# A change to a kernel

A Trainium2 kernel in raw Bass. Each change is traced through the code before it is run; then its result is given, and at the end why.

## The inputs

The reference program's inputs, by name, type and shape:

~~~text
L0_attn_hidden_states: float32 [4, 256, 512]
L0_attn_Wqkv: float32 [512, 544]
L0_attn_Wo: float32 [512, 512]
L0_ffn_qweight_gu: uint32 [64, 2752]
L0_ffn_qzeros_gu: uint32 [4, 344]
L0_ffn_scales_gu: float32 [4, 2752]
L0_ffn_g_idx_gu: int32 [512]
L0_ffn_qweight_down: uint32 [172, 512]
L0_ffn_qzeros_down: uint32 [10, 64]
L0_ffn_scales_down: float32 [10, 512]
L0_ffn_g_idx_down: int32 [1376]
~~~

## The kernel

This version passes the check below. Parts that the changes do not touch are left out, as marked.

~~~python
from contextlib import ExitStack
import numpy as np
import concourse.bass as bass
from concourse import mybir
F32 = mybir.dt.float32
F32R = mybir.dt.float32r
BF16 = mybir.dt.bfloat16
I32 = mybir.dt.int32
U32 = mybir.dt.uint32
ALU = mybir.AluOpType
ACT = mybir.ActivationFunctionType
AX_X = mybir.AxisListType.X
P = 128
EPS = 1e-5
def alibi_slopes(n):
    cp2 = 2 ** int(np.floor(np.log2(n)))
    base = 2.0 ** (-2.0 ** (-(np.log2(cp2) - 3)))
    return [float(np.float32(v)) for v in base ** np.arange(1, n + 1, dtype=np.float64)]
class Steps:
    def __init__(self, eng, sem, base=0):
        self.eng, self.sem, self.base, self.n = eng, sem, base, 0
    def did(self, ins):
        ins.then_inc(self.sem, 1)
        self.n += 1
    def wait(self):
        self.eng.wait_ge(self.sem, self.base + self.n)
def macaron_block(nc, x_in, w_qkv, w_o, qw_gu, qz_gu, sc_gu, gi_gu, qw_d, qz_d, sc_d, gi_d, out):
    B, S, D = x_in.shape
    T = B * S
    HD = (w_qkv.shape[1] - D) // 2
    NH = D // HD
    F = qw_d.shape[0] * 8
    G_GU, G_D = sc_gu.shape[0], sc_d.shape[0]
    TT = T // P
    KT = D // P
    NJ = (F + P - 1) // P
    HALF = 4 * P
    NHALF = T // HALF
    JA = 3
    FA, FB = JA * P, F - JA * P
    NG = NH // 4
    SLOPES = alibi_slopes(NH)
    RC = 2 * F + D
    KC = D + F
    EARLY = 2 * P
    assert (D, HD, S, TT % 4, NHALF) == (512, 16, 2 * P, 0, 2)
    def jw(j):
        return min(P, F - j * P)
    x_tiles = x_in.rearrange("b (t p) d -> (b t) p d", p=P)
    out_tiles = out.rearrange("b (t p) d -> (b t) p d", p=P)
    spill = nc.dram_tensor("gate_up_tail", (P, 2 * KT * 2 * FB), F32, kind="Internal").ap()
    at = [(nc.sbuf_base + 31) // 32 * 32]
    def place(name, shape, dt, size):
        t = nc.alloc_sbuf_tensor_at(name, shape, dt, offset=at[0])
        n = int(np.prod(shape[1:])) * size
        at[0] += (n + 31) // 32 * 32
        return t
# ... lines 58 to 75 left out
    dq_at = at[0]
    table = place("table", [P, RC], BF16, 2)
    onehot = place("onehot", [P, KC], BF16, 2)
    raw = place("raw", [P, 4, 512], I32, 4)
# ... lines 80 to 88 left out
    sraw = place("sraw", [P, RC], F32, 4)
    zint = place("zint", [P, RC], I32, 4)
    zraw = place("zraw", [P, RC // 8], I32, 4)
    gint = place("gint", [P, KC], I32, 4)
    gflt = place("gflt", [P, KC], F32, 4)
    assert at[0] <= top
    at[0] = dq_at
# ... lines 96 to 110 left out
    inv16 = place("inv16", [P, 2, 8, HD], F32, 4)
    assert at[0] <= top, (at[0], top)
    assert top <= nc.sbuf_usable_end, (top, nc.sbuf_usable_end)
    ctx = ExitStack()
    with ctx:
        bank = [ctx.enter_context(nc.psum_tensor(f"bank{n}", [P, 512], F32)) for n in range(8)]
        acc = bank[0:4]
        gate_ps, up_ps, z_ps, s_ps = bank[4], bank[5], bank[6], bank[7]
        def sem(name):
            return ctx.enter_context(nc.semaphore(name))
        x_in_s = [sem(f"x_loaded{n}") for n in range(5)]
        z_in = sem("zeros_loaded")
        gi_in = sem("groups_loaded")
        sa_in = sem("scales_early_loaded")
        sb_in = sem("scales_rest_loaded")
        raw_in = [sem(f"raw_loaded{n}") for n in range(4)]
        aw_in = sem("attn_weights_loaded")
        zeroed = sem("load_buffers_zeroed")
        zeroed_a = sem("early_scales_zeroed")
        consts = sem("consts_ready")
        rows_ok = sem("row_numbers_ready")
        pool_step = sem("pool_step")
        dve_step = sem("dve_step")
        z_unpacked = sem("zeros_unpacked")
        z_tab = sem("zeros_in_table")
        s_early = sem("early_scales_in_table")
        s_conv = sem("scale_part_converted")
        s_sub = sem("scale_rest_computed")
        oh_gu = sem("onehot_gate_up_ready")
        oh_d = sem("onehot_down_ready")
# ... lines 141 to 182 left out
        NC = 3 * NJ
        LAST = NG * B - 1
        early_gu = slice(0, EARLY)
        strips = vp[:, :, :, :].rearrange("p b k (h n) -> p b k h n", n=64 + HD)
        def tile_no(kind, s, t):
            return {"ffn": 4 * s + t + (8 if s >= 2 else 0), "attn": 8 + 2 * s + t}[kind]
        def chunk(c):
            if c < 2:
                return 0, c
            if c == NC - 1:
                return NJ - 1, 2
            j, kind = divmod(c - 2, 3)
            return (j, 2) if kind == 2 else (j + 1, kind)
        chunk_no = {chunk(c): c for c in range(NC)}
        def w_gu(part, kt, gu, j):
            if j < JA:
                return w_a[:, part, kt, gu, j * P:(j + 1) * P]
            return w_b[:, part, kt, gu, (j - JA) * P:(j - JA) * P + jw(j)]
        def dq_dst(part, c):
            j, kind = chunk(c)
            if kind == 2:
                return w_d[0:jw(j), part, j, :]
            if j < JA:
                return w_a[:, part, 2 * kind:2 * kind + 2, :, j * P:(j + 1) * P]
            return w_b[:, part, 2 * kind:2 * kind + 2, :, (j - JA) * P:(j - JA) * P + jw(j)]
        def chunk_of(buf, c):
            j, kind = chunk(c)
            if kind == 2:
                return buf[0:jw(j), 0:D]
            return buf[:, 0:4 * jw(j)].rearrange("p (k g n) -> p k g n", k=2, g=2)
        def gu_cols(t, cols):
            return t[:, 0:2 * F].rearrange("p (g n) -> p g n", g=2)[:, :, cols]
        @block.sync
        def _(sp):
            def load_raw(c):
                j, kind = chunk(c)
                if c >= 4:
                    sp.wait_ge(dq_mul, c - 3)
                if kind == 2:
                    src = bass.AP(qw_d.tensor, j * (P // 8) * D, [[D, jw(j) // 8], [0, 8], [1, D]])
                    sp.dma_start(raw[0:jw(j), c % 4, :], src).then_inc(raw_in[c % 4], 16)
                    return
                for k in range(2):
                    for g in range(2):
                        row0 = (2 * kind + k) * (P // 8)
                        src = bass.AP(qw_gu.tensor, row0 * 2 * F + g * F + j * P,
                                      [[2 * F, P // 8], [0, 8], [1, jw(j)]])
                        n = (2 * k + g) * jw(j)
                        sp.dma_start(raw[:, c % 4, n:n + jw(j)], src).then_inc(raw_in[c % 4], 16)
            for t in range(4):
                sp.dma_start(x[:, t, :], x_tiles[t]).then_inc(x_in_s[t], 16)
            sp.dma_start(gint[:, D:KC], bass.AP(gi_d.tensor, 0, [[0, P], [1, F]])).then_inc(gi_in, 16)
            for c in range(3):
                load_raw(c)
            for t in range(4, TT):
                sp.dma_start(x[:, t, :], x_tiles[t]).then_inc(x_in_s[4], 16)
            for c in range(3, NC):
                load_raw(c)
            sp.wait_ge(w_lo, NC)
            qkv_rows = w_qkv.rearrange("(k p) n -> p k n", p=P)
            sp.dma_start(wqkv[:, :, 0:D], qkv_rows[:, :, 0:D]).then_inc(aw_in, 16)
            sp.dma_start(wqkv[:, :, D + 8 * HD:D + 9 * HD], qkv_rows[:, :, D + HD:D + 2 * HD])\
                .then_inc(aw_in, 16)
            for k in range(KT):
                src = qkv_rows[:, k, D:D + HD].unsqueeze(1).to_broadcast([P, 8, HD])
                sp.dma_start(wqkv[:, k, D:D + 8 * HD].rearrange("p (c n) -> p c n", c=8), src)\
                    .then_inc(aw_in, 16)
            sp.dma_start(wo[:, :, :], w_o.rearrange("(k p) n -> p k n", p=P)).then_inc(aw_in, 16)
            tail = w_b[:, :, :, :, :].bitcast(F32).rearrange("p a k g n -> p (a k g n)")
            sp.dma_start(spill, tail).then_inc(spilled, 16)
            sp.wait_ge(spilled, 16)
            sp.wait_ge(a_pv, LAST + 1)
            sp.wait_ge(a_norm, LAST + 1)
            sp.dma_start(tail, spill).then_inc(refilled, 16)
            sp.wait_ge(refilled, 16)
            for t in range(TT):
                sp.wait_ge(x_upd, TT + t + 1)
                sp.dma_start(out_tiles[t], x[:, t, :]).then_inc(stored, 16)
            sp.wait_ge(stored, 16 * TT)
        @block.gpsimd
        def _(pool):
            st = Steps(pool, pool_step)
            st.did(nc.gpsimd.iota(pid[:, 0:1], [[0, 1]], base=0, channel_multiplier=1))
            nc.gpsimd.memset(zraw[:, :], 0).then_inc(zeroed, 1)
            nc.gpsimd.memset(gu_cols(sraw, slice(EARLY, F)), 0.0).then_inc(zeroed, 1)
            st.did(nc.gpsimd.memset(ident[:, :], 0.0))
            st.did(nc.gpsimd.iota(dist[:, 0, :], [[1, P]], base=0, channel_multiplier=-1,
                                  allow_small_or_imprecise_dtypes=True))
            st.did(nc.gpsimd.iota(dist[:, 1:3, :], [[P, 2], [1, P]], base=-P, channel_multiplier=-1,
                                  allow_small_or_imprecise_dtypes=True))
            st.wait()
            nc.gpsimd.affine_select(out=ident[:, :], in_=ident[:, :], compare_op=ALU.not_equal, fill=1.0,
                                    base=0, pattern=[[-1, P]], channel_multiplier=1).then_inc(consts, 1)
            for n in (0, 2):
                nc.gpsimd.affine_select(out=dist[:, n, :], in_=dist[:, n, :], compare_op=ALU.is_ge,
                                        fill=-1e33, base=0, pattern=[[-1, P]],
                                        channel_multiplier=1).then_inc(consts, 1)
            pool.wait_ge(gi_in, 32)
            pool.wait_ge(rows_ok, 1)
            gi, gf = gint[:, D:KC], gflt[:, D:KC]
            st.did(nc.gpsimd.tensor_scalar(gf.bitcast(I32), gi, 0.0, float(G_D), ALU.is_lt, ALU.mult))
            st.wait()
            st.did(nc.gpsimd.tensor_tensor(gi, gf.bitcast(I32), gi, ALU.add))
            st.wait()
            st.did(nc.gpsimd.tensor_scalar(gf, gi, float(G_D - 1), 0.0, ALU.min, ALU.max))
            st.wait()
            nc.gpsimd.tensor_scalar(onehot[:, D:KC], gf, row32[:, :], None, ALU.is_equal).then_inc(oh_d, 1)
            for c in range(NC):
                pool.wait_ge(w_hi, c + 1)
                nc.gpsimd.tensor_tensor(dq_dst(1, c), chunk_of(wf[:, c % 2, :], c),
                                        dq_dst(0, c).bitcast(F32), ALU.subtract).then_inc(w_lo, 1)
            pool.wait_ge(spilled, 16)
            pool.wait_ge(up_ok, 2 * NJ)
            nc.gpsimd.memset(vp[:, :, :, :], 0.0).then_inc(vp_set, 1)
        @block.scalar
        def _(act):
            act.dma_start(gint[:, 0:D], bass.AP(gi_gu.tensor, 0, [[0, P], [1, D]])).then_inc(gi_in, 16)
            act.wait_ge(zeroed, 1)
            act.dma_start(zraw[96:96 + G_GU, 0:F // 4], qz_gu).then_inc(z_in, 16)
            act.dma_start(zraw[96:96 + G_D, F // 4:RC // 8], qz_d).then_inc(z_in, 16)
            act.wait_ge(zeroed_a, 2)
            gu3 = sc_gu.rearrange("r (g n) -> r g n", g=2)
            for r in range(3):
                act.dma_start(gu_cols(sraw[32 * r:32 * r + G_GU, :], early_gu), gu3[:, :, early_gu])\
                    .then_inc(sa_in, 16)
                act.dma_start(sraw[32 * r:32 * r + G_D, 2 * F:RC], sc_d).then_inc(sa_in, 16)
            act.wait_ge(zeroed, 2)
            for r in range(3):
                act.dma_start(gu_cols(sraw[32 * r:32 * r + G_GU, :], slice(EARLY, F)),
                              gu3[:, :, EARLY:F]).then_inc(sb_in, 16)
            act.wait_ge(z_unpacked, 8)
            nc.scalar.copy(gu_cols(table[96:128, :], early_gu), gu_cols(zint[96:128, :], early_gu))\
                .then_inc(z_tab, 1)
            nc.scalar.copy(table[96:128, 2 * F:RC], zint[96:128, 2 * F:RC]).then_inc(z_tab, 1)
            def xt_high(s, t):
                act.wait_ge(tr_ok, tile_no("ffn", s, t) + 1)
                src = bank[6 + t % 2][:, :].rearrange("p (k n) -> p k n", k=KT)
                nc.scalar.copy(xt[:, 0, :, t * P:(t + 1) * P], src).then_inc(xt_hi, 1)
            def dq_high(c):
                act.wait_ge(dq_mul, c + 1)
                nc.scalar.copy(dq_dst(0, c), chunk_of(wf[:, c % 2, :], c)).then_inc(w_hi, 1)
            def silu(s, j):
                n = NJ * s + j
                act.wait_ge(gate_ok, n + 1)
                if n >= 2:
                    act.wait_ge(h_ok, n - 1)
                nc.scalar.activation(sil[0:jw(j), n % 2, :], gate_ps[0:jw(j), :], ACT.Silu)\
                    .then_inc(sil_ok, 1)
            def h_high(s, j):
                n = NJ * s + j
                act.wait_ge(h_ok, n + 1)
                if n >= 2:
                    act.wait_ge(down_ok, n - 1)
                nc.scalar.copy(hs[0:jw(j), n % 2, 0, :], hf[0:jw(j), n % 2, :]).then_inc(h_hi, 1)
            def x_copy(b):
                for t in range(2):
                    act.wait_ge(tr_ok, tile_no("attn", b, t) + 1)
                    nc.scalar.copy(xa[:, :, t * P:(t + 1) * P],
                                   bank[6 + t][:, :].rearrange("p (k n) -> p k n", k=KT)).then_inc(a_xt, 1)
            def k_high(b):
                act.wait_ge(a_kv, b + 1)
                for h in range(4):
                    nc.scalar.activation(kp[:, b % 2, 0, h, :], bank[6][:, 0:S], ACT.Copy,
                                         scale=headmask[:, h:h + 1]).then_inc(a_khi, 1)
            def q_high(b, i):
                act.wait_ge(a_q, 2 * b + i + 1)
                for g in range(4 * i, 4 * i + 4):
                    src = bank[7 - i][64 * (g % 2):64 * (g % 2) + 64, (g // 2 % 2) * S:(g // 2 % 2 + 1) * S]
                    nc.scalar.activation(qp[0:64, b % 2, g, :], src, ACT.Copy, scale=HD ** -0.5)\
                        .then_inc(a_qhi, 1)
            def scale_rest(r):
                rows = 96 - 32 * r
                if r == 0:
                    act.wait_ge(sb_in, 48)
                else:
                    act.wait_ge(s_sub, r)
                nc.scalar.copy(gu_cols(table[0:rows, :], slice(EARLY, F)),
                               gu_cols(sraw[0:rows, :], slice(EARLY, F))).then_inc(s_conv, 1)
            for t in range(4):
                xt_high(0, t)
            nc.scalar.copy(gu_cols(table[96:128, :], slice(EARLY, F)),
                           gu_cols(zint[96:128, :], slice(EARLY, F))).then_inc(z_tab, 1)
            scale_rest(0)
            dq_high(0)
            dq_high(1)
            for j in range(NJ):
                dq_high(3 * j + 2)
                silu(0, j)
                if j + 1 < NJ:
                    dq_high(3 * j + 3)
                if j == 0:
                    scale_rest(1)
                h_high(0, j)
                if j + 1 < NJ:
                    dq_high(3 * j + 4)
                if j == 0:
                    scale_rest(2)
            for t in range(4):
                xt_high(1, t)
            for j in range(NJ):
                silu(1, j)
                h_high(1, j)
                if j == 6:
                    act.wait_ge(w_lo, NC)
                    x_copy(0)
            act.wait_ge(spilled, 16)
            k_high(0)
            q_high(0, 0)
            q_high(0, 1)
            def exps(n):
                act.wait_ge(a_max, n + 1)
                g, u = divmod(n, 3)
                if u == 0 and g >= 2:
                    act.wait_ge(a_inv, g - 1)
                heads, w, first = (4, P, 0) if u == 0 else (2, S, 2 + 2 * u)
                for h in range(heads):
                    r = sc[:, n % 4, h * w:(h + 1) * w]
                    ins = nc.scalar.activation(r, r, ACT.Exp, bias=nmax[:, n % 4, h:h + 1],
                                               accum_out=sums[:, g % 2, first + h:first + h + 1])
                ins.then_inc(a_exp, 1)
            def exp_t(n):
                g, u = divmod(n, 3)
                act.wait_ge(a_pt, n + 1)
                heads = pt[:, g % 2, :].rearrange("p (h n) -> p h n", h=4)
                if u == 0:
                    dst, src = heads[:, :, 0:P], bank[2 + n % 2][:, :].rearrange("p (h n) -> p h n", h=4)
                else:
                    dst = heads[:, 2 * u - 2:2 * u, P:3 * P]
                    src = bank[2 + n % 2][:, :].rearrange("p (h n) -> p h n", h=2)
                nc.scalar.copy(dst, src).then_inc(a_ptc, 1)
            def between(m):
                b, g = divmod(m, NG)
                if b + 1 < B:
                    if g == 1:
                        x_copy(b + 1)
                    if g == 3:
                        k_high(b + 1)
                    if g in (4, 5):
                        q_high(b + 1, g - 4)
                elif g in (4, 5):
                    xt_high(2, 2 * g - 8)
                    xt_high(2, 2 * g - 7)
            def rden_copy(g):
                act.wait_ge(a_pv, g + 1)
                if g >= 2:
                    act.wait_ge(a_norm, g - 1)
                nc.scalar.copy(rden[0:64, g % 2, :], bank[4 + g % 2][0:64, S:2 * S]).then_inc(a_rden, 1)
            for n in range(3):
                exps(n)
# ... lines 432 to 451 left out
        def _(dve):
            st = Steps(dve, dve_step)
            def moments(tiles):
                for t in tiles:
                    st.did(nc.vector.bn_stats(stats[:, t % 4, :], x[:, t, :]))
                st.wait()
                for t in tiles:
                    st.did(nc.vector.bn_aggr(mv[:, t, :], stats[:, t % 4, :]))
            def rstd_seed(half):
                a, u, y = nwt[:, 0, :], nwt[:, 1, :], rstd[:, 4 * half:4 * half + 4]
                st.wait()
                st.did(nc.vector.tensor_scalar(a, mv[:, 4 * half:4 * half + 4, 1], EPS, None, ALU.add))
                st.wait()
                st.did(nc.vector.tensor_scalar(u.bitcast(I32), a.bitcast(I32), 1, None,
                                               ALU.logical_shift_right))
                st.wait()
                st.did(nc.vector.tensor_scalar(y.bitcast(I32), u.bitcast(I32), -1.0, float(0x5f3759df),
                                               ALU.mult, ALU.add))
                st.did(nc.vector.tensor_scalar(a, a, -0.5, None, ALU.mult))
            def rstd_step(half):
                a, u, y = nwt[:, 0, :], nwt[:, 1, :], rstd[:, 4 * half:4 * half + 4]
                st.wait()
                st.did(nc.vector.tensor_tensor(u, y, y, ALU.mult))
                st.wait()
                st.did(nc.vector.tensor_tensor(u, u, a, ALU.mult))
                st.wait()
                st.did(nc.vector.scalar_tensor_tensor(out=y, in0=u, scalar=1.5, in1=y, op0=ALU.add,
                                                      op1=ALU.mult))
            def rstds(half):
                rstd_seed(half)
                for _ in range(3):
                    rstd_step(half)
                st.wait()
            def xn_tile(n, tile):
                if n >= 2:
                    dve.wait_ge(tr_ok, n - 1)
                nc.vector.tensor_scalar(xn[:, n % 2, :], x[:, tile, :], mv[:, tile, 0:1],
                                        rstd[:, tile:tile + 1], ALU.subtract, ALU.mult).then_inc(xn_ok, 1)
            def xt_low(s, t):
                dve.wait_ge(xt_hi, 4 * s + t + 1)
                src = bank[6 + t % 2][:, :].rearrange("p (k n) -> p k n", k=KT)
                nc.vector.tensor_tensor(xt[:, 1, :, t * P:(t + 1) * P], src,
                                        xt[:, 0, :, t * P:(t + 1) * P].bitcast(F32), ALU.subtract)\
                    .then_inc(xt_lo, 1)
            def ffn_xn(s, t):
                xn_tile(tile_no("ffn", s, t), 4 * (s % 2) + t)
            def dequant(c):
                j, kind = chunk(c)
                dve.wait_ge(raw_in[c % 4], sum(16 if chunk(k)[1] == 2 else 64
                                               for k in range(c % 4, c + 1, 4)))
                rows = jw(j) if kind == 2 else P
                flat = raw[0:rows, c % 4, 0:(D if kind == 2 else 4 * jw(j))]
                st.did(nc.vector.tensor_scalar(flat, flat, shifts[0:rows, :], 15,
                                               ALU.logical_shift_right, ALU.bitwise_and))
                if c >= 2:
                    dve.wait_ge(w_lo, c - 1)
                dve.wait_ge(dq_bc, c + 1)
                st.wait()
                w = chunk_of(wf[:, c % 2, :], c)
                st.did(nc.vector.scalar_tensor_tensor(out=w, in0=chunk_of(raw[:, c % 4, :], c), scalar=1.0,
                                                      in1=chunk_of(z_ps, c), op0=ALU.subtract,
                                                      op1=ALU.subtract))
                st.wait()
                nc.vector.tensor_tensor(w, w, chunk_of(s_ps, c), ALU.mult).then_inc(dq_mul, 1)
            def h_mul(s, j):
                n = NJ * s + j
                dve.wait_ge(up_ok, n + 1)
                dve.wait_ge(sil_ok, n + 1)
                if n >= 2:
                    dve.wait_ge(h_hi, n - 1)
                nc.vector.tensor_tensor(hf[0:jw(j), n % 2, :], sil[0:jw(j), n % 2, :],
                                        up_ps[0:jw(j), :], ALU.mult).then_inc(h_ok, 1)
            def h_low(s, j):
                n = NJ * s + j
                dve.wait_ge(h_hi, n + 1)
                nc.vector.tensor_tensor(hs[0:jw(j), n % 2, 1, :], hf[0:jw(j), n % 2, :],
                                        hs[0:jw(j), n % 2, 0, :].bitcast(F32), ALU.subtract)\
                    .then_inc(h_lo, 1)
            def ffn_out(s):
                dve.wait_ge(down_ok, NJ * (s + 1))
                for t in range(4):
                    r = x[:, 4 * (s % 2) + t, :]
                    nc.vector.scalar_tensor_tensor(out=r, in0=acc[t][:, :], scalar=0.5, in1=r,
                                                   op0=ALU.mult, op1=ALU.add).then_inc(x_upd, 1)
            nc.vector.memset(gu_cols(sraw[0:96, :], early_gu), 0.0).then_inc(zeroed_a, 1)
            nc.vector.memset(sraw[0:96, 2 * F:RC], 0.0).then_inc(zeroed_a, 1)
            dve.wait_ge(pool_step, 1)
            st.did(nc.vector.tensor_scalar(shifts[:, :], pid[:, 0:1], 7, 2, ALU.bitwise_and,
                                           ALU.logical_shift_left))
            st.did(nc.vector.tensor_scalar(pid[:, 1:2], pid[:, 0:1], 31, None, ALU.bitwise_and))
            st.did(nc.vector.tensor_scalar(pid[:, 2:3], pid[:, 0:1], 63, 4, ALU.bitwise_and,
                                           ALU.logical_shift_right))
            st.wait()
            nc.vector.tensor_copy(row32[:, :], pid[:, 1:2]).then_inc(rows_ok, 1)
            st.did(nc.vector.tensor_copy(hsel[:, :], pid[:, 2:3]))
            st.wait()
            for h in range(4):
                st.did(nc.vector.tensor_scalar(headmask[:, h:h + 1], hsel[:, :], float(h), None,
                                               ALU.is_equal))
            for t in range(4):
                dve.wait_ge(x_in_s[t], 16)
                st.did(nc.vector.bn_stats(stats[:, t, :], x[:, t, :]))
            st.wait()
            for t in range(4):
                st.did(nc.vector.bn_aggr(mv[:, t, :], stats[:, t, :]))
            dve.wait_ge(z_in, 32)
            z = zint[96:128, :].rearrange("p (w e) -> p w e", e=8)
            for e in range(8):
                nc.vector.tensor_scalar(z[:, :, e], zraw[96:128, :], 4 * e, 15,
                                        ALU.logical_shift_right, ALU.bitwise_and).then_inc(z_unpacked, 1)
            rstds(0)
            ffn_xn(0, 0)
            ffn_xn(0, 1)
            dve.wait_ge(gi_in, 32)
            gi, gf = gint[:, 0:D], gflt[:, 0:D]
            dve.wait_ge(rows_ok, 1)
            st.did(nc.vector.tensor_scalar(gf, gi, 0.0, float(G_GU), ALU.is_lt, ALU.mult))
            st.wait()
            st.did(nc.vector.tensor_tensor(gf, gf, gi, ALU.add))
            st.wait()
            st.did(nc.vector.tensor_scalar(gf, gf, float(G_GU - 1), 0.0, ALU.min, ALU.max))
            st.wait()
            nc.vector.tensor_scalar(onehot[:, 0:D], gf, row32[:, :], None, ALU.is_equal).then_inc(oh_gu, 1)
            for t in range(2):
                xt_low(0, t)
                ffn_xn(0, t + 2)
            dve.wait_ge(sa_in, 96)
            for rows in (96, 64, 32):
                for cols in (lambda t: gu_cols(t, early_gu), lambda t: t[:, 2 * F:RC]):
                    ins = nc.vector.tensor_copy(cols(table[0:rows, :]), cols(sraw[0:rows, :]))
                    if rows == 32:
                        ins.then_inc(s_early, 1)
                    else:
                        st.did(ins)
                if rows > 32:
                    st.wait()
                    for cols in (lambda t: gu_cols(t, early_gu), lambda t: t[:, 2 * F:RC]):
                        st.did(nc.vector.tensor_tensor(cols(sraw[0:rows - 32, :]), cols(sraw[0:rows - 32, :]),
                                                       cols(table[0:rows - 32, :]), ALU.subtract))
                    st.wait()
            for t in range(2, 4):
                xt_low(0, t)
            dequant(0)
            dequant(1)
            def scale_remainder(r):
                dve.wait_ge(s_conv, r + 1)
                rows = 64 - 32 * r
                cols = gu_cols(sraw[0:rows, :], slice(EARLY, F))
                nc.vector.tensor_tensor(cols, cols, gu_cols(table[0:rows, :], slice(EARLY, F)),
                                        ALU.subtract).then_inc(s_sub, 1)
            for t in range(4):
                dve.wait_ge(x_in_s[4], 64)
            for j in range(NJ):
                dequant(3 * j + 2)
                if j + 1 < NJ:
                    dequant(3 * j + 3)
                if j == 0:
                    scale_remainder(0)
                h_mul(0, j)
                if j + 1 < NJ:
                    dequant(3 * j + 4)
                if j == 0:
                    scale_remainder(1)
                h_low(0, j)
                if j == NJ - 3:
                    moments(range(4, 6))
                if j == NJ - 2:
                    moments(range(6, 8))
                    rstds(1)
                    ffn_xn(1, 0)
                    ffn_xn(1, 1)
            for t in range(4):
                xt_low(1, t)
                if t < 2:
                    ffn_xn(1, t + 2)
            ffn_out(0)
            for j in range(NJ):
                h_mul(1, j)
                h_low(1, j)
                if j == 2:
                    dve.wait_ge(x_upd, 4)
                    moments(range(4))
                if j == 3:
                    rstds(0)
                    for t in range(2):
                        xn_tile(tile_no("attn", 0, t), t)
            def k_low(b):
                if b == 0:
                    dve.wait_ge(vp_set, 1)
                dve.wait_ge(a_khi, 4 * b + 4)
                for kt in range(2):
                    v4 = bank[6][:, S + kt * HD * 4:S + (kt + 1) * HD * 4].rearrange("p (h n) -> p h n", h=4)
                    nc.vector.tensor_copy(strips[:, b % 2, kt, :, 0:HD], v4).then_inc(a_vp, 1)
                for h in range(4):
                    nc.vector.scalar_tensor_tensor(out=kp[:, b % 2, 1, h, :], in0=bank[6][:, 0:S],
                                                   scalar=headmask[:, h:h + 1],
                                                   in1=kp[:, b % 2, 0, h, :].bitcast(F32),
                                                   op0=ALU.mult, op1=ALU.subtract).then_inc(a_klo, 1)
            def q_low(b, i):
                dve.wait_ge(a_qhi, NG * b + 4 * i + 4)
                for g in range(4 * i, 4 * i + 4):
                    src = bank[7 - i][64 * (g % 2):64 * (g % 2) + 64, (g // 2 % 2) * S:(g // 2 % 2 + 1) * S]
                    nc.vector.scalar_tensor_tensor(out=qp[64:128, b % 2, g, :], in0=src, scalar=HD ** -0.5,
                                                   in1=qp[0:64, b % 2, g, :].bitcast(F32),
                                                   op0=ALU.mult, op1=ALU.subtract).then_inc(a_qlo, 1)
            def attn_out(b, t):
                dve.wait_ge(a_y, 2 * b + t + 1)
                r = x[:, 2 * b + t, :]
                nc.vector.tensor_tensor(r, bank[7 - t][:, :], r, ALU.add).then_inc(a_x, 1)
# ... lines 661 to 664 left out
            def unit(n):
                return (4, P) if n % 3 == 0 else (2, S)
            def biased(n):
# ... lines 668 to 673 left out
                for h in range(heads):
                    slope = SLOPES[4 * (g % NG) + (h if u == 0 else 2 * u - 2 + h)]
                    ins = nc.vector.scalar_tensor_tensor(
                        out=sc[:, n % 4, h * w:(h + 1) * w], in0=d, scalar=slope,
                        in1=bank[n % 2][:, h * w:(h + 1) * w], op0=ALU.mult, op1=ALU.add)
                ins.then_inc(a_sb, 1)
            def maxima(n):
                heads, w = unit(n)
                dve.wait_ge(a_sb, n + 1)
                nc.vector.tensor_reduce(nmax[:, n % 4, 0:heads],
                                        sc[:, n % 4, :].rearrange("p (h n) -> p h n", h=heads),
                                        AX_X, ALU.max, negate=True).then_inc(a_max, 1)
            def inverses(g):
                dve.wait_ge(a_exp, 3 * g + 3)
                nc.vector.reciprocal(inv[:, g % 2, :], sums[:, g % 2, :]).then_inc(a_inv, 1)
            def inverse_copies(g):
                dve.wait_ge(a_inv, g + 1)
                if g >= 2:
                    dve.wait_ge(a_pv, g - 1)
                nc.vector.tensor_copy(inv16[:, g % 2, :, :],
                                      inv[:, g % 2, :].unsqueeze(2).to_broadcast([P, 8, HD]))\
                    .then_inc(a_inv16, 1)
            def normalise(g):
                o, b = bank[4 + g % 2], g // NG
                dve.wait_ge(a_rden, g + 1)
                r = 64 * (g % 2)
                nc.vector.tensor_tensor(at_t[r:r + 64, b % 2, g % NG // 2, :], o[0:64, 0:S],
                                        rden[0:64, g % 2, :], ALU.mult).then_inc(a_norm, 1)
            def between(m):
# ... lines 703 to 711 left out
                if b + 2 < B and g == 7:
                    st.wait()
                    for t in range(2):
                        xn_tile(tile_no("attn", b + 2, t), 2 * b + 4 + t)
# ... lines 716 to 727 left out
                else:
# ... lines 729 to 731 left out
                    if g in (2, 4):
                        st.wait()
                        ffn_xn(2, g - 2)
                        ffn_xn(2, g - 1)
# ... lines 736 to 787 left out
        def _(pe):
            def transposes(n, ps):
                pe.wait_ge(xn_ok, n + 1)
                for k in range(KT):
                    ins = nc.tensor.transpose(ps[:, k * P:(k + 1) * P], xn[:, n % 2, k * P:(k + 1) * P],
                                              ident[:, :])
                ins.then_inc(tr_ok, 1)
            def ffn_transposes(s, t):
                if t >= 2:
                    pe.wait_ge(xt_lo, 4 * s + t - 1)
                transposes(tile_no("ffn", s, t), bank[6 + t % 2])
            def broadcasts(c):
# ... lines 800 to 802 left out
                if c == chunk_no[EARLY // P, 0]:
                    pe.wait_ge(s_conv, 3)
                    pe.wait_ge(z_tab, 3)
                if c >= 1:
                    pe.wait_ge(dq_mul, c)
                for ps, lo, hi in ((z_ps, 96, 128), (s_ps, 0, 96)):
# ... lines 809 to 811 left out
                    else:
                        for k in range(2):
                            kt = 2 * kind + k
                            ins = nc.tensor.matmul(
                                ps[:, 2 * k * jw(j):2 * (k + 1) * jw(j)].rearrange("p (g n) -> p g n", g=2),
                                onehot[lo:hi, kt * P:(kt + 1) * P],
                                gu_cols(table[lo:hi, :], slice(j * P, j * P + jw(j))), start=True, stop=True)
                ins.then_inc(dq_bc, 1)
            PARTS = ((0, 0), (1, 0), (0, 1))
            def gate_up(s, j, gu):
# ... lines 822 to 829 left out
                if n >= 1:
                    pe.wait_ge(*((sil_ok, n) if gu == 0 else (h_ok, n)))
                ps = (gate_ps, up_ps)[gu]
                for k in range(KT):
# ... lines 834 to 836 left out
                    for q, (a, b) in enumerate(PARTS):
                        ins = nc.tensor.matmul(ps[0:jw(j), :], w_gu(a, k, gu, j), xt[:, b, k, :],
                                               start=(k == 0 and q == 0), stop=(k == KT - 1 and q == 2))
                ins.then_inc((gate_ok, up_ok)[gu], 1)
            def down(s, j):
                n = NJ * s + j
# ... lines 843 to 849 left out
                for t in range(4):
                    for q, (a, b) in enumerate(PARTS):
                        ins = nc.tensor.matmul(acc[t][:, :], hs[0:jw(j), n % 2, a, t * P:(t + 1) * P],
                                               w_d[0:jw(j), b, j, :],
                                               start=(j == 0 and q == 0), stop=(j == NJ - 1 and q == 2))
                ins.then_inc(down_ok, 1)
            def project_k(b):
                pe.wait_ge(a_xt, 2 * b + 2)
                if b == 0:
                    pe.wait_ge(aw_in, 16 * (KT + 3))
                for k in range(KT):
                    nc.tensor.matmul(bank[6][:, 0:S], wqkv[:, k, D:D + 8 * HD], xa[:, k, :], start=(k == 0),
                                     stop=(k == KT - 1))
            def project_v(kt):
                for k in range(KT):
                    v_cols = wqkv[:, k, D + 8 * HD:D + 9 * HD].unsqueeze(1).to_broadcast([P, 4, HD])
                    o = bank[6][:, S + kt * 4 * HD:S + (kt + 1) * 4 * HD].rearrange("p (h n) -> p h n", h=4)
                    ins = nc.tensor.matmul(o, xa[:, k, kt * P:(kt + 1) * P], v_cols,
                                           start=(k == 0), stop=(k == KT - 1))
                if kt == 1:
                    ins.then_inc(a_kv, 1)
            def project_q(b, i, steps):
                if i == 1 and steps[0] == 0:
                    pe.wait_ge(a_klo, 4 * b + 4)
                    pe.wait_ge(a_vp, 2 * b + 2)
                for n in steps:
                    m, k = divmod(n, KT)
                    ins = nc.tensor.matmul(bank[7 - i][:, m * S:(m + 1) * S],
                                           wqkv[:, k, (2 * i + m) * P:(2 * i + m + 1) * P], xa[:, k, :],
                                           start=(k == 0), stop=(k == KT - 1))
                if steps[-1] == 2 * KT - 1:
                    ins.then_inc(a_q, 1)
            def scores(n):
                g, u = divmod(n, 3)
# ... lines 884 to 892 left out
                for part in range(2):
# ... lines 894 to 897 left out
                    ins = nc.tensor.matmul(bank[n % 2][:, :].rearrange("p (h n) -> p h n", h=k.shape[1]),
                                           q, k, start=(part == 0), stop=(part == 1))
                ins.then_inc(a_s, 1)
            def exp_transposes(n):
                pe.wait_ge(a_exp, n + 1)
                if n >= 2:
                    pe.wait_ge(a_ptc, n - 1)
                for i in range(4):
                    ins = nc.tensor.transpose(bank[2 + n % 2][:, i * P:(i + 1) * P],
                                              sc[:, n % 4, i * P:(i + 1) * P], ident[:, :])
                ins.then_inc(a_pt, 1)
            def weighted_values(g, heads):
                b = g // NG
                if heads[0] == 0:
                    if g % NG == 0:
                        pe.wait_ge(a_vp, 2 * b + 2)
                    if g >= 2:
                        pe.wait_ge(a_norm, g - 1)
                pe.wait_ge(a_ptc, 3 * g + (3 if heads[-1] >= 2 else 2))
                o = bank[4 + g % 2]
                for h in heads:
# ... lines 919 to 924 left out
                if heads[-1] == 3:
                    pe.wait_ge(a_inv16, g + 1)
                    for t in range(2):
                        src = inv16[:, g % 2, 4 * t:4 * t + 4, :].rearrange("p h n -> p (h n)")
                        ins = nc.tensor.transpose(o[0:64, S + t * P:S + (t + 1) * P], src, ident[:, :])
                    ins.then_inc(a_pv, 1)
            def project_out(b, t, steps):
                pe.wait_ge(a_norm, NG * (b + 1))
                for k in steps:
                    ins = nc.tensor.matmul(bank[7 - t][:, :], at_t[:, b % 2, k, t * P:(t + 1) * P],
                                           wo[:, k, :], start=(k == 0), stop=(k == KT - 1))
                if steps[-1] == KT - 1:
                    ins.then_inc(a_y, 1)
            def extra(m, u):
                b, g = divmod(m, NG)
# ... lines 940 to 975 left out
            for j in range(NJ):
# ... lines 977 to 983 left out
                else:
                    pe.wait_ge(dq_mul, NC)
                    ffn_transposes(1, 0)
                    ffn_transposes(1, 1)
# ... lines 988 to 1041 left out
_INS = ["L0_attn_hidden_states", "L0_attn_Wqkv", "L0_attn_Wo", "L0_ffn_qweight_gu", "L0_ffn_qzeros_gu",
        "L0_ffn_scales_gu", "L0_ffn_g_idx_gu", "L0_ffn_qweight_down", "L0_ffn_qzeros_down",
        "L0_ffn_scales_down", "L0_ffn_g_idx_down"]
def kernel(**inputs):
# ... lines 1046 to 1049 left out
    for name in _INS:
# ... lines 1051 to 1054 left out
        args.append(nc.dram_tensor(f"in_{name}", a.shape, mybir.dt.from_np(a.dtype), kind="ExternalInput").ap())
    shape = inputs["L0_attn_hidden_states"].shape
    out = nc.dram_tensor("out", shape, F32, kind="ExternalOutput").ap()
# ... lines 1058 to 1061 left out
~~~

## The check

Each version is built for the chip and then run in the instruction-level simulator with its race detector on. The run must end, and the outputs must be finite and agree with the reference within bounds. A version can fail by a data race, a semaphore race, a deadlock, NaN or inf, wrong values, a read of memory that it has not written, or a refusal by the build. The simulator fills memory that was never written with NaN and refuses most reads of bytes that still belong to an earlier tile.

## Change 1, to the kernel above

~~~diff
--- before.py
+++ after.py
@@ -42,7 +42,7 @@
     SLOPES = alibi_slopes(NH)
     RC = 2 * F + D
     KC = D + F
-    EARLY = 2 * P
+    EARLY = 3 * P
     assert (D, HD, S, TT % 4, NHALF) == (512, 16, 2 * P, 0, 2)
     def jw(j):
         return min(P, F - j * P)
@@ -120,7 +120,8 @@
             return ctx.enter_context(nc.semaphore(name))
         x_in_s = [sem(f"x_loaded{n}") for n in range(5)]
         z_in = sem("zeros_loaded")
-        gi_in = sem("groups_loaded")
+        gi_in = sem("gate_up_groups_loaded")
+        gi_d_in = sem("down_groups_loaded")
         sa_in = sem("scales_early_loaded")
         sb_in = sem("scales_rest_loaded")
         raw_in = [sem(f"raw_loaded{n}") for n in range(4)]
@@ -231,12 +232,14 @@
                         sp.dma_start(raw[:, c % 4, n:n + jw(j)], src).then_inc(raw_in[c % 4], 16)
             for t in range(4):
                 sp.dma_start(x[:, t, :], x_tiles[t]).then_inc(x_in_s[t], 16)
-            sp.dma_start(gint[:, D:KC], bass.AP(gi_d.tensor, 0, [[0, P], [1, F]])).then_inc(gi_in, 16)
-            for c in range(3):
+            for c in range(2):
+                load_raw(c)
+            sp.dma_start(gint[:, D:KC], bass.AP(gi_d.tensor, 0, [[0, P], [1, F]])).then_inc(gi_d_in, 16)
+            for c in range(2, 4):
                 load_raw(c)
             for t in range(4, TT):
                 sp.dma_start(x[:, t, :], x_tiles[t]).then_inc(x_in_s[4], 16)
-            for c in range(3, NC):
+            for c in range(4, NC):
                 load_raw(c)
             sp.wait_ge(w_lo, NC)
             qkv_rows = w_qkv.rearrange("(k p) n -> p k n", p=P)
@@ -264,7 +267,7 @@
             st = Steps(pool, pool_step)
             st.did(nc.gpsimd.iota(pid[:, 0:1], [[0, 1]], base=0, channel_multiplier=1))
             nc.gpsimd.memset(zraw[:, :], 0).then_inc(zeroed, 1)
-            nc.gpsimd.memset(gu_cols(sraw, slice(EARLY, F)), 0.0).then_inc(zeroed, 1)
+            nc.gpsimd.memset(gu_cols(sraw[0:32, :], slice(EARLY, F)), 0.0).then_inc(zeroed, 1)
             st.did(nc.gpsimd.memset(ident[:, :], 0.0))
             st.did(nc.gpsimd.iota(dist[:, 0, :], [[1, P]], base=0, channel_multiplier=-1,
                                   allow_small_or_imprecise_dtypes=True))
@@ -277,7 +280,7 @@
                 nc.gpsimd.affine_select(out=dist[:, n, :], in_=dist[:, n, :], compare_op=ALU.is_ge,
                                         fill=-1e33, base=0, pattern=[[-1, P]],
                                         channel_multiplier=1).then_inc(consts, 1)
-            pool.wait_ge(gi_in, 32)
+            pool.wait_ge(gi_d_in, 16)
             pool.wait_ge(rows_ok, 1)
             gi, gf = gint[:, D:KC], gflt[:, D:KC]
             st.did(nc.gpsimd.tensor_scalar(gf.bitcast(I32), gi, 0.0, float(G_D), ALU.is_lt, ALU.mult))
@@ -296,20 +299,16 @@
             nc.gpsimd.memset(vp[:, :, :, :], 0.0).then_inc(vp_set, 1)
         @block.scalar
         def _(act):
-            act.dma_start(gint[:, 0:D], bass.AP(gi_gu.tensor, 0, [[0, P], [1, D]])).then_inc(gi_in, 16)
             act.wait_ge(zeroed, 1)
             act.dma_start(zraw[96:96 + G_GU, 0:F // 4], qz_gu).then_inc(z_in, 16)
             act.dma_start(zraw[96:96 + G_D, F // 4:RC // 8], qz_d).then_inc(z_in, 16)
+            act.dma_start(gint[:, 0:D], bass.AP(gi_gu.tensor, 0, [[0, P], [1, D]])).then_inc(gi_in, 16)
             act.wait_ge(zeroed_a, 2)
             gu3 = sc_gu.rearrange("r (g n) -> r g n", g=2)
-            for r in range(3):
-                act.dma_start(gu_cols(sraw[32 * r:32 * r + G_GU, :], early_gu), gu3[:, :, early_gu])\
-                    .then_inc(sa_in, 16)
-                act.dma_start(sraw[32 * r:32 * r + G_D, 2 * F:RC], sc_d).then_inc(sa_in, 16)
+            act.dma_start(gu_cols(sraw[0:G_GU, :], early_gu), gu3[:, :, early_gu]).then_inc(sa_in, 16)
+            act.dma_start(sraw[0:G_D, 2 * F:RC], sc_d).then_inc(sa_in, 16)
             act.wait_ge(zeroed, 2)
-            for r in range(3):
-                act.dma_start(gu_cols(sraw[32 * r:32 * r + G_GU, :], slice(EARLY, F)),
-                              gu3[:, :, EARLY:F]).then_inc(sb_in, 16)
+            act.dma_start(gu_cols(sraw[0:G_GU, :], slice(EARLY, F)), gu3[:, :, EARLY:F]).then_inc(sb_in, 16)
             act.wait_ge(z_unpacked, 8)
             nc.scalar.copy(gu_cols(table[96:128, :], early_gu), gu_cols(zint[96:128, :], early_gu))\
                 .then_inc(z_tab, 1)
@@ -351,13 +350,13 @@
                     nc.scalar.activation(qp[0:64, b % 2, g, :], src, ACT.Copy, scale=HD ** -0.5)\
                         .then_inc(a_qhi, 1)
             def scale_rest(r):
-                rows = 96 - 32 * r
+                rows = slice(64 - 32 * r, 96 - 32 * r)
                 if r == 0:
-                    act.wait_ge(sb_in, 48)
+                    act.wait_ge(sb_in, 16)
                 else:
                     act.wait_ge(s_sub, r)
-                nc.scalar.copy(gu_cols(table[0:rows, :], slice(EARLY, F)),
-                               gu_cols(sraw[0:rows, :], slice(EARLY, F))).then_inc(s_conv, 1)
+                nc.scalar.copy(gu_cols(table[rows, :], slice(EARLY, F)),
+                               gu_cols(sraw[0:32, :], slice(EARLY, F))).then_inc(s_conv, 1)
             for t in range(4):
                 xt_high(0, t)
             nc.scalar.copy(gu_cols(table[96:128, :], slice(EARLY, F)),
@@ -366,18 +365,22 @@
             dq_high(0)
             dq_high(1)
             for j in range(NJ):
-                dq_high(3 * j + 2)
+                if j + 1 < NJ:
+                    dq_high(3 * j + 2)
                 silu(0, j)
                 if j + 1 < NJ:
                     dq_high(3 * j + 3)
-                if j == 0:
-                    scale_rest(1)
-                h_high(0, j)
                 if j + 1 < NJ:
+                    h_high(0, j)
                     dq_high(3 * j + 4)
-                if j == 0:
-                    scale_rest(2)
-            for t in range(4):
+                if j < 2:
+                    scale_rest(j + 1)
+                if j == NJ - 1:
+                    dq_high(NC - 1)
+                    xt_high(1, 0)
+                    xt_high(1, 1)
+                    h_high(0, j)
+            for t in range(2, 4):
                 xt_high(1, t)
             for j in range(NJ):
                 silu(1, j)
@@ -533,8 +536,8 @@
                     r = x[:, 4 * (s % 2) + t, :]
                     nc.vector.scalar_tensor_tensor(out=r, in0=acc[t][:, :], scalar=0.5, in1=r,
                                                    op0=ALU.mult, op1=ALU.add).then_inc(x_upd, 1)
-            nc.vector.memset(gu_cols(sraw[0:96, :], early_gu), 0.0).then_inc(zeroed_a, 1)
-            nc.vector.memset(sraw[0:96, 2 * F:RC], 0.0).then_inc(zeroed_a, 1)
+            nc.vector.memset(gu_cols(sraw[0:32, :], early_gu), 0.0).then_inc(zeroed_a, 1)
+            nc.vector.memset(sraw[0:32, 2 * F:RC], 0.0).then_inc(zeroed_a, 1)
             dve.wait_ge(pool_step, 1)
             st.did(nc.vector.tensor_scalar(shifts[:, :], pid[:, 0:1], 7, 2, ALU.bitwise_and,
                                            ALU.logical_shift_left))
@@ -562,7 +565,7 @@
             rstds(0)
             ffn_xn(0, 0)
             ffn_xn(0, 1)
-            dve.wait_ge(gi_in, 32)
+            dve.wait_ge(gi_in, 16)
             gi, gf = gint[:, 0:D], gflt[:, 0:D]
             dve.wait_ge(rows_ok, 1)
             st.did(nc.vector.tensor_scalar(gf, gi, 0.0, float(G_GU), ALU.is_lt, ALU.mult))
@@ -575,19 +578,19 @@
             for t in range(2):
                 xt_low(0, t)
                 ffn_xn(0, t + 2)
-            dve.wait_ge(sa_in, 96)
-            for rows in (96, 64, 32):
+            dve.wait_ge(sa_in, 32)
+            for row0 in (64, 32, 0):
                 for cols in (lambda t: gu_cols(t, early_gu), lambda t: t[:, 2 * F:RC]):
-                    ins = nc.vector.tensor_copy(cols(table[0:rows, :]), cols(sraw[0:rows, :]))
-                    if rows == 32:
+                    ins = nc.vector.tensor_copy(cols(table[row0:row0 + 32, :]), cols(sraw[0:32, :]))
+                    if row0 == 0:
                         ins.then_inc(s_early, 1)
                     else:
                         st.did(ins)
-                if rows > 32:
+                if row0 > 0:
                     st.wait()
                     for cols in (lambda t: gu_cols(t, early_gu), lambda t: t[:, 2 * F:RC]):
-                        st.did(nc.vector.tensor_tensor(cols(sraw[0:rows - 32, :]), cols(sraw[0:rows - 32, :]),
-                                                       cols(table[0:rows - 32, :]), ALU.subtract))
+                        st.did(nc.vector.tensor_tensor(cols(sraw[0:32, :]), cols(sraw[0:32, :]),
+                                                       cols(table[row0:row0 + 32, :]), ALU.subtract))
                     st.wait()
             for t in range(2, 4):
                 xt_low(0, t)
@@ -595,9 +598,9 @@
             dequant(1)
             def scale_remainder(r):
                 dve.wait_ge(s_conv, r + 1)
-                rows = 64 - 32 * r
-                cols = gu_cols(sraw[0:rows, :], slice(EARLY, F))
-                nc.vector.tensor_tensor(cols, cols, gu_cols(table[0:rows, :], slice(EARLY, F)),
+                rows = slice(64 - 32 * r, 96 - 32 * r)
+                cols = gu_cols(sraw[0:32, :], slice(EARLY, F))
+                nc.vector.tensor_tensor(cols, cols, gu_cols(table[rows, :], slice(EARLY, F)),
                                         ALU.subtract).then_inc(s_sub, 1)
             for t in range(4):
                 dve.wait_ge(x_in_s[4], 64)
@@ -605,25 +608,31 @@
                 dequant(3 * j + 2)
                 if j + 1 < NJ:
                     dequant(3 * j + 3)
-                if j == 0:
-                    scale_remainder(0)
+                else:
+                    for t in range(2):
+                        xt_low(1, t)
+                        ffn_xn(1, t + 2)
                 h_mul(0, j)
                 if j + 1 < NJ:
                     dequant(3 * j + 4)
-                if j == 0:
-                    scale_remainder(1)
                 h_low(0, j)
+                if j < 2:
+                    scale_remainder(j)
+                if j == NJ - 5:
+                    moments(range(4, 6))
+                if j == NJ - 4:
+                    moments(range(6, 8))
+                    rstd_seed(1)
                 if j == NJ - 3:
-                    moments(range(4, 6))
+                    rstd_step(1)
+                    rstd_step(1)
                 if j == NJ - 2:
-                    moments(range(6, 8))
-                    rstds(1)
+                    rstd_step(1)
+                    st.wait()
                     ffn_xn(1, 0)
                     ffn_xn(1, 1)
-            for t in range(4):
+            for t in range(2, 4):
                 xt_low(1, t)
-                if t < 2:
-                    ffn_xn(1, t + 2)
             ffn_out(0)
             for j in range(NJ):
                 h_mul(1, j)
~~~

### Trace

1. The diff, hunk by hunk.
- `EARLY` goes from `2 * P` to `3 * P`, moving the early/rest boundary in `sraw`, `table` and `zint`, and the gate in `broadcasts`.
- `gi_in` is split: a new semaphore `gi_d_in` covers `gint[:, D:KC]`.
- SP reorders its loads: raw 0 and 1, then the down groups, raw 2 and 3, the x tiles, and the remaining raw chunks.
- Pool zeroes only `sraw[0:32]` in the rest columns and waits on `gi_d_in` 16.
- ACT loads the gate/up groups later, and scales go to rows 0 to G-1 only (`sa_in` 32, `sb_in` 16).
- `scale_rest` copies `sraw[0:32]` into `table[rows]`, a 32-row slice at 64, 32, 0.
- ACT's dequant loop is reordered: `scale_rest(1)` and `scale_rest(2)` move to j = 0 and j = 1, and `xt_high(1, 0)` and `(1, 1)` move ahead of the last `h_high`.
- DVE zeroes only `sraw[0:32]`, waits on `gi_in` 16 and `sa_in` 32, and its split loop walks `row0` over 64, 32, 0.
- `scale_remainder` subtracts `table[rows]` from `sraw[0:32]`.
- DVE's loop moves `moments`, the rstd steps, `xt_low` and `ffn_xn`.

2. `EARLY` = 384. `chunk_no[EARLY // P, 0]` is `chunk_no[3, 0]`. With `divmod(c - 2, 3)` = (2, 0), c = 8 maps to (3, 0). Chunks 0 to 7 use gate/up j = 0, 1, 2 only, which are columns 0 to 383, so the early table suffices. The gate still stands before the first use of column 384. The Pool memset, ACT loads and copies all use `slice(EARLY, F)`, so every column has one owner.

3. Group semaphores. `gi_d_in` receives one DMA's 16, and Pool waits 16 before reading `gint[:, D:KC]`. `gi_in` now receives one 16 from ACT, and DVE waits 16. Neither can be filled by a different transfer. ACT's group load sits behind `act.wait_ge(zeroed, 1)`, whose producer is Pool's memset of `zraw`, before any Pool wait. It closes.

4. SP loads. Raw slots are c % 4, and `load_raw` waits only for c >= 4 (`sp.wait_ge(dq_mul, c - 3)`). Chunk 3 is the first user of slot 3, so loading it before the later x tiles needs no wait. `raw_in` counts are per slot and unchanged.

5. Are scale rows written before they are read? DVE zeroes `sraw[0:32]` in the early and down columns, with `zeroed_a` reaching 2; ACT waits 2, then DMAs rows 0 to G-1. `sa_in` ends at 2 × 16 = 32, as awaited. The rest columns have Pool's second `zeroed`, ACT's wait for 2, one DMA and `sb_in` 16. No later line reads `sraw` above row 31: the copies use `sraw[0:32, :]`, and the subtractions write the same rows. This closes.

6. Values of the split. Formerly rows 64:96 held the first bf16 part, 32:64 the second and 0:32 the third. Now `row0` = 64 receives bf16 of `sraw`, `sraw` loses it, then 32 and 0 follow. The sum over the 96 one-hot rows is the same. Each copy has one SBUF input at partition 0 and an output at 64, 32 or 0 over 32 rows; `q_high` in this kernel likewise moves partitions 64:128 to 0:64 with one input.

7. Is the subtraction legal on the Vector engine? The line is `nc.vector.tensor_tensor(cols(sraw[0:32, :]), cols(sraw[0:32, :]), cols(table[row0:row0 + 32, :]), ALU.subtract)`. `sraw` and `table` both come from `place`, hence SBUF. At `row0` = 64, input 0 starts at partition 0 and input 1 at partition 64. At `row0` = 32 the starts are 0 and 32. The dtypes, fp32 and bf16, are as before; the starts differ.

The Trainium skill's page on VectorE: DVE Perf Modes says that the compiler back end compares the start partitions of the SBUF inputs of `tensor_tensor` and refuses the instruction with NCC_IBIR297 when they differ. The old line read `sraw[0:rows - 32, :]` and `table[0:rows - 32, :]`, both from partition 0.

The same page describes such an instruction as one that may hang with a later Vector instruction, so the rule is not only a matter of speed.

8. Does any unaltered instruction already mix starts, which would cast doubt on the rule here? `q_low` pairs `bank[7 - i][64:128]` with `qp[0:64]`, but the first is PSUM, leaving one SBUF tensor input. `normalise` pairs PSUM `o` with `rden[0:64]`. `xt_low` pairs PSUM with SBUF. `h_low`, `dequant` and Pool's subtraction have matching starts. No printed Vector instruction pairs SBUF inputs from different starts, so the suspicion stands.

9. `scale_remainder` repeats it: `cols` is `sraw[0:32]` and the other input is `table[rows, :]`, with `rows` 64:96 for r = 0 and 32:64 for r = 1. That makes two more offending pairs, each traced unconditionally.

10. Does the moved scale work deadlock? ACT at j = 0 ends with `scale_rest(1)` awaiting `s_sub` 1, which DVE gives after `h_low(0, 0)`; that needs `h_hi` 1, issued by ACT earlier. At j = 1 `scale_rest(2)` awaits `s_sub` 2, after DVE's `h_low(0, 1)`. `broadcasts(8)` awaits `s_conv` 3. It also awaits `dq_mul` 8, that is `dequant(7)`, which DVE issues after `h_mul(0, 1)`; so `gate_up(0, 1)` had to be ahead of it on the PE already. `dequant(8)` follows `scale_remainder(1)`. No cycle shows.

11. Last trip, j = NJ - 1. ACT runs `silu`, `dq_high(NC - 1)`, `xt_high(1, 0)`, `xt_high(1, 1)`, then `h_high`. DVE runs `dequant(NC - 1)`, then `xt_low(1, 0)`, `ffn_xn(1, 2)`, `xt_low(1, 1)`, `ffn_xn(1, 3)`, `h_mul`. The `xt_low` calls need `xt_hi` 5 and 6, whose producers need `tr_ok` from `ffn_transposes(1, 0)` and `(1, 1)`, after `dq_mul` NC. ACT reaches them without `h_mul(0, NJ - 1)`. Whether the PE's last up matmul, still reading `xt`, precedes those transposes lies in the left-out lines around `gate_up`; no finding is taken from it.

12. Rstd: `moments` at NJ - 5 and NJ - 4, then `rstd_seed(1)`, two steps at NJ - 3, and a third with `st.wait()` at NJ - 2 before `ffn_xn(1, 0)`. That is three steps, as `rstds` has, each opening with `st.wait()`; no other user of `nwt` is printed between. It closes.

13. Weighing. Semaphore counts, coverage of `sraw` and the split's arithmetic close. Four Vector `tensor_tensor` instructions take two SBUF inputs with starts 0 and 64, or 0 and 32, and the back end refuses such a pair. This does not depend on a schedule and is met at build, before any simulation. The forecast is a refusal by the build.

Verdict before the run: the build refuses it (chance of passing: 6 in 100).

### Result

The version failed with a data race.

~~~text
RaceCondition: Serialization hazard (Vector (DVE) instruction with SBUF inputs in different quadrants then Vector (DVE) read through the second SBUF read interface): the earlier instruction is DVE instruction #80 and engine DVE is only synchronized with DVE instructions through #77 when the current instruction issues; the earlier instruction's two SBUF tensor inputs start in different quadrants (groups of 32 partitions), the current one has two SBUF tensor inputs or may run in a two-port perf mode (trn2: and reads a quadrant of the earlier one's second input), and the engine does not wait until it is empty before any instruction after the earlier one, the current one included: it can hang.
Earlier instruction:
I-1634 : DVE TensorTensor wait:S[scale_part_converted]>=1 out=[dt.float32@sraw_74_set+384:[[3264, 32], [1376, 2], [1, 992]]] in=[dt.float32@sraw_74_set+384:[[3264, 32], [1376, 2], [1, 992]], dt.bfloat16@table_66_set+209280:[[3264, 32], [1376, 2], [1, 992]]] op=AluOpType.subtract  update:S[scale_rest_computed]++1
Current instruction:
I-1636 : DVE TensorScalarPtr wait:S[raw_loaded1]>=128 out=[dt.int32@raw_68_set+512:[[2048, 128], [1, 512]]] in=[dt.int32@raw_68_set+512:[[2048, 128], [1, 512]], dt.int32@shifts_57_set:[[1, 128], [1, 1]], 15] op0=AluOpType.logical_shift_right reverse0=False op1=AluOpType.bitwise_and reverse1=False apply_transpose=False is_tensor_scalar_addr=False is_scalar_tensor_tensor=False is_tensor_tensor_scan=False negate_second_output=False  update:S[dve_step]++1
~~~

## Trying a fix

Steps 7 and 9 found it. I-1634 is `scale_remainder(0)`: `sraw` starts at partition 0, `table` at 64 (209280 = 64 × 3264 + 384). I-1636, `dequant(5)`, follows unwaited across all quadrants. All four subtractions need equal starts; a wait alone would leave step 7's refused pairs.

~~~diff
--- before.py
+++ after.py
@@ -356,5 +356,8 @@
                 else:
                     act.wait_ge(s_sub, r)
-                nc.scalar.copy(gu_cols(table[rows, :], slice(EARLY, F)),
+                if r < 2:
+                    nc.scalar.copy(gu_cols(table[rows, :], slice(EARLY, F)),
+                                   gu_cols(sraw[0:32, :], slice(EARLY, F)))
+                nc.scalar.copy(gu_cols(table[0:32, :], slice(EARLY, F)),
                                gu_cols(sraw[0:32, :], slice(EARLY, F))).then_inc(s_conv, 1)
             for t in range(4):
@@ -582,5 +585,7 @@
             for row0 in (64, 32, 0):
                 for cols in (lambda t: gu_cols(t, early_gu), lambda t: t[:, 2 * F:RC]):
-                    ins = nc.vector.tensor_copy(cols(table[row0:row0 + 32, :]), cols(sraw[0:32, :]))
+                    if row0 > 0:
+                        nc.vector.tensor_copy(cols(table[row0:row0 + 32, :]), cols(sraw[0:32, :]))
+                    ins = nc.vector.tensor_copy(cols(table[0:32, :]), cols(sraw[0:32, :]))
                     if row0 == 0:
                         ins.then_inc(s_early, 1)
@@ -591,5 +596,5 @@
                     for cols in (lambda t: gu_cols(t, early_gu), lambda t: t[:, 2 * F:RC]):
                         st.did(nc.vector.tensor_tensor(cols(sraw[0:32, :]), cols(sraw[0:32, :]),
-                                                       cols(table[row0:row0 + 32, :]), ALU.subtract))
+                                                       cols(table[0:32, :]), ALU.subtract))
                     st.wait()
             for t in range(2, 4):
@@ -599,7 +604,6 @@
             def scale_remainder(r):
                 dve.wait_ge(s_conv, r + 1)
-                rows = slice(64 - 32 * r, 96 - 32 * r)
                 cols = gu_cols(sraw[0:32, :], slice(EARLY, F))
-                nc.vector.tensor_tensor(cols, cols, gu_cols(table[rows, :], slice(EARLY, F)),
+                nc.vector.tensor_tensor(cols, cols, gu_cols(table[0:32, :], slice(EARLY, F)),
                                         ALU.subtract).then_inc(s_sub, 1)
             for t in range(4):
~~~

Every scale subtraction now reads `sraw` and `table` from partition 0, so no mixed pair remains. Rows 0:32 of `table` hold each part in turn and end with the third. The added copies carry no increment; the next copy on the same engine signals after them, so all counts stand, and `s_sub` guards the overwrite. The chief risk is a fault hidden until now in the reordered last trip, whose PE lines are left out. Chance of passing: 82 in 100.

The patched version passed the check.

The run confirms that no mixed pair stays exposed; nothing ran on a chip. The patch cures the fault, at the price of four more Vector copies and two more Scalar ones. "All four subtractions" is wrong: six are issued, four early and two in `scale_remainder`. "step 7's refused pairs" is wrong too: the failing build had passed. The early-split hunks were not tested alone, and those pairs were already safe. "Need equal starts" is too strict as well: by the rule in the message, a wait on each `scale_remainder` subtraction before the next dequantisation would also have removed the hazard.

## Why change 1 failed

The deciding rule is in the message and on the Trainium skill's VectorE page: an instruction with two SBUF tensor inputs in different start quadrants can hang with a later one that reads its second input's quadrant through the second interface, unless a wait on it, an explicit DRAIN or a held instruction comes first, and the later one itself may be the held one. Here the later one is not held, since its inputs and output start in quadrant 0, as the earlier one's first input and output do.

Formerly both inputs started at partition 0. By the page's model a chip can hang too, if the `tensor_scalar` takes the two-port mode.

The trace in hindsight. Step 7 found the pair and noted that it "may hang with a later Vector instruction", yet step 13 forecast only the refusal. Whether this build applies NCC_IBIR297 was assumed. The result shows that it does not refuse these operands: the failing version got past the build and was stopped by the race detector.

Step 9 named `scale_remainder` without looking at its successor. The printed order shows it: after `scale_remainder(j)` at j = 0 comes `dequant(3 * j + 2)` with j = 1, whose only wait before its first instruction is on `raw_in`. The early splits were safe in the failing version: the second subtraction of each pair is held, because its `table` start differs from the quadrant of the last first input, and `st.wait()` follows.

Step 13 miscounts: two `row0` values times two column sets give four subtractions, and `scale_remainder` adds two, six in all. The patched version gives all six equal starts, so its pass says nothing about the refusal.

To carry over. When a change makes a VectorE instruction take two SBUF tensor inputs from different start quadrants, check each later VectorE instruction for a shared second-interface quadrant, up to the first wait on that instruction, the first explicit DRAIN or the first held instruction.
